# A change to a kernel

A Trainium2 kernel in raw Bass. Each change is traced through the code before it is run; then its result is given, and at the end why.

## The inputs

The reference program's inputs, by name, type and shape:

~~~text
L0_attn_x: float32 [2, 512, 512]
L0_attn_in_proj_w: float32 [18560, 512]
L0_attn_conv_w: float32 [10240, 1, 4]
L0_attn_conv_b: float32 [10240]
L0_attn_dt_bias: float32 [128]
L0_attn_A_log: float32 [128]
L0_attn_D: float32 [128]
L0_attn_norm_w: float32 [8192]
L0_attn_out_proj_w: float32 [512, 8192]
L0_ffn_W: float32 [512, 512]
L0_ffn_b: float32 [512]
L0_ffn_A: float32 [16, 16, 512]
L0_ffn_B: float32 [16, 512, 16]
L0_ffn_probs: float32 [16]
~~~

## The kernel

This version passes the check below. Parts that the changes do not touch are left out, as marked.

~~~python
from contextlib import ExitStack
import numpy as np
import concourse.bass as bass
from concourse import mybir
F32 = mybir.dt.float32
F32R = mybir.dt.float32r
ALU = mybir.AluOpType
ACT = mybir.ActivationFunctionType
BATCH, SEQ, HID = 2, 512, 512
HEADS, HEAD_DIM, STATE, GROUPS, TAPS = 128, 64, 128, 8, 4
INTER = HEADS * HEAD_DIM
P = 128
CHUNKS = SEQ // P
LATER = CHUNKS - 1
KT = HID // P
UNITS = INTER // GROUPS // P
# ... lines 17 to 19 left out
ALL = GROUPS * UNITS
GROUP_TILES = 2 + 2 * UNITS
NEXT_B, NEXT_C = 12, 15
# ... lines 23 to 29 left out
def reached(eng, semaphore, value):
    if not isinstance(value, int) or value > 0:
        eng.wait_ge(semaphore, value)
# ... lines 33 to 35 left out
def unit(g, last, j):
# ... lines 37 to 40 left out
    return None if last else (g + 1, j - UNITS, UNITS * g + j)
# ... lines 42 to 47 left out
def splits_of(g, last, j):
    ahead = unit(g, last, j + 2)
    first = {4: [(g, NEXT_B)], 5: [(g, NEXT_C)]}.get(j, []) if not last else []
    return first + ([(ahead[0], place(ahead[0], ahead[1]) + i) for i in range(2)] if ahead else [])
def emptied(k, c):
    return CHUNKS * (k - 2) + c + 1
def flushed(j):
    return [(j - 2 - j % 2 + i) % RING for i in range(2)]
def build(nc, x, w_in, w_dt, conv_bc, unit_cols, dt_bias, a_log, w_out, w_dense, lora_a, lora_b, probs,
          bias, out):
    scratch = lambda name, shape: nc.dram_tensor(name, shape, F32, kind="Internal").ap()
    sums_dram = scratch("sums_dram", [BATCH * ALL, PAIR * SEQ])
    grown_dram = scratch("grown_dram", [BATCH * ALL, PAIR * SEQ])
# ... lines 61 to 65 left out
    with ExitStack() as ctx:
        sb = lambda name, shape, dt=F32: ctx.enter_context(nc.sbuf_tensor(name, shape, dt))
        psum = lambda name, shape: ctx.enter_context(nc.psum_tensor(name, shape, F32))
        banks = (psum("x_bank", [P, BATCH, SEQ]), psum("g_bank", [P, BATCH, SEQ]), psum("d_bank", [P, BATCH, SEQ]),
                 psum("turn_bank", [P, SEQ]), psum("state_bank", [P, SEQ]))
        mean_col = sb("mean_col", [P, 2])
        eps_col = sb("eps_col", [P, 1])
        tap_bc, cols = sb("tap_bc", [P, 2, TAPS + 1]), sb("cols", [P, UNITS, TAPS + 3])
# ... lines 74 to 76 left out
        ident, causal = sb("ident", [P, P]), sb("causal", [P, P])
        buffers = (sb("raw", [P, RAW, KT, P]), sb("w_high", [P, SPLIT, KT, P], F32R),
                   sb("w_low", [P, SPLIT, KT, P], F32R), tap_bc, cols, sb("bc_conv", [P, 2, BATCH, SEQ]))
# ... lines 80 to 82 left out
        counts = tuple(sem(n) for n in ("w_high_ready", "w_low_ready", "projected", "bc_tap0_ready", "bc_tap_chain",
                                        "bc_conv_ready"))
        prologue(nc, banks, x_high, x_low, mixed, ident, causal, mean_col, eps_col, buffers, loads, counts, x_tokens,
                 w_dt, dt_bias, a_log, w_dense, lora_a, lora_b, probs, w_in, conv_bc, unit_cols, dense_dram,
                 sums_dram, grown_dram, table_dram, chunk_dram)
        mixer(nc, banks, x_high, x_low, mixed, ident, causal, mean_col, eps_col, buffers, loads, counts, w_in,
              conv_bc, unit_cols, w_out, bias, dense_dram, sums_dram, grown_dram, table_dram, chunk_dram,
              out_tokens)
def prologue(nc, banks, x_high, x_low, mixed, ident, causal, mean_col, eps_col, buffers, loads, counts, x_tokens, w_dt,
             dt_bias, a_log, w_dense, lora_a, lora_b, probs, w_in, conv_bc, unit_cols, dense_dram, sums_dram,
             grown_dram, table_dram, chunk_dram):
    raw, w_high, w_low, tap_bc, cols, bc_conv = buffers
    raw_in, tap_bc_in, cols_in, stored, dense_stored = loads
    w_high_ready, w_low_ready, projected, bc_tap0_ready, bc_tap_chain, bc_conv_ready = counts
    x_bank, g_bank, d_bank, turn_bank, state_bank = banks
    bank = [x_bank[:, 0], x_bank[:, 1], g_bank[:, 0], g_bank[:, 1], d_bank[:, 0], d_bank[:, 1], turn_bank[:], state_bank[:]]
    TB = BATCH * CHUNKS
    ER = lora_a.shape[0] // P
    TURNS = 4
    lora_bank = [bank[i] for i in (2, 3, 6, 7)]
    with ExitStack() as ctx:
        sb = lambda name, shape, dt=F32: ctx.enter_context(nc.sbuf_tensor(name, shape, dt))
# ... lines 105 to 180 left out
        def _(pool):
            pool.memset(ident[:], 0.0).then_inc(ident_ready, 1)
# ... lines 183 to 187 left out
            pool.affine_select(out=ident[:], in_=ident[:], compare_op=ALU.not_equal, fill=1.0, base=0,
# ... lines 189 to 196 left out
        def _(pe):
            pe.wait_ge(ident_ready, 6)
            def turn_x(tb):
# ... lines 200 to 202 left out
                for k in range(KT):
                    mm = pe.transpose(bank[tb % TURNS][:, k * P:(k + 1) * P], xn[:, tb % 2, k * P:(k + 1) * P],
                                      ident[:])
                mm.then_inc(turned, 1)
            def dt_of(b):
                pe.wait_ge(low_ready, CHUNKS * (b + 1))
                for k in range(KT):
                    pe.matmul(bank[4 + b][:], wdt_high[:, k], x_high[:, b, k], start=(k == 0), stop=False)
                    pe.matmul(bank[4 + b][:], wdt_high[:, k], x_low[:, b, k], start=False, stop=False)
                    mm = pe.matmul(bank[4 + b][:], wdt_low[:, k], x_high[:, b, k], start=False, stop=(k == KT - 1))
                mm.then_inc(dt_product, 1)
            def lora(k):
                for r in range(ER):
                    mm = pe.matmul(lora_bank[k][:], la[:, r, k * P:(k + 1) * P], lb[:, r], start=(r == 0),
                                   stop=(r == ER - 1))
                mm.then_inc(lora_product, 1)
            def project(t, b):
                to = bank[BATCH * t + b]
                pe.wait_ge(w_low_ready, t + 1)
                if t == 1:
                    pe.wait_ge(dense_ready, 2)
                for k in range(KT):
                    pe.matmul(to, w_high[:, t, k], x_high[:, b, k], start=(k == 0), stop=False)
                    pe.matmul(to, w_high[:, t, k], x_low[:, b, k], start=False, stop=False)
                    mm = pe.matmul(to, w_low[:, t, k], x_high[:, b, k], start=False, stop=(k == KT - 1))
                mm.then_inc(projected, 1)
            def turn_table(i):
# ... lines 230 to 234 left out
                for c in range(CHUNKS):
                    mm = pe.transpose(bank[4 + i % 2][:, c * P:(c + 1) * P], src[:, b, c * P:(c + 1) * P], ident[:])
                mm.then_inc(table_turned, 1)
# ... lines 238 to 246 left out
            project(0, 0)
            project(0, 1)
            turn_table(0)
            turn_table(1)
            project(1, 0)
            for i in range(2, 6):
                turn_table(i)
            project(1, 1)
        @block.scalar
        def _(s):
# ... lines 257 to 259 left out
            def high_of(tb):
                b, c = tb // CHUNKS, tb % CHUNKS
                s.wait_ge(turned, tb + 1)
                s.activation(x_high[:, b, :, c * P:(c + 1) * P],
                             bank[tb % TURNS][:].rearrange("p (k t) -> p k t", k=KT),
                             ACT.Copy).then_inc(high_ready, 1)
# ... lines 266 to 278 left out
            for tb in range(TB + 2):
# ... lines 280 to 283 left out
                if tb == 4:
                    s.wait_ge(small_in, 48)
                    s.activation(wdt_high[:], wdt[:], ACT.Copy).then_inc(wdt_ready, 1)
            s.activation(a_neg[:], alog[:], ACT.Exp).then_inc(a_exp_ready, 1)
            s.wait_ge(lora_in, 48)
            for r in range(ER):
                s.activation(lb[:, r], lb[:, r], ACT.Copy, scale=pr[:, r:r + 1]).then_inc(lora_ready, 1)
            for t in range(SPLIT):
                s.wait_ge(raw_in[t], 16)
                s.activation(w_high[:, t], raw[:, t], ACT.Copy).then_inc(w_high_ready, 1)
# ... lines 294 to 301 left out
            s.activation(bc_conv[:, 0], x_bank[:], ACT.Identity, scale=tap_bc[:, 0, TAPS - 1:TAPS],
                         bias=tap_bc[:, 0, TAPS:TAPS + 1]).then_inc(bc_tap0_ready, 1)
            for b in range(BATCH):
# ... lines 305 to 312 left out
                s.activation(chunk_decay[:, b], grown[:, b, P - 1::P], ACT.Copy).then_inc(chunk_ready, 1)
        @block.vector
        def _(v):
# ... lines 316 to 424 left out
            for i in range(1, TAPS):
                if i > 1:
                    v.wait_ge(bc_tap_chain, i - 1)
                v.scalar_tensor_tensor(out=bc_conv[:, 0, :, i:], in0=x_bank[:, :, 0:SEQ - i],
                                       scalar=tap_bc[:, 0, TAPS - 1 - i:TAPS - i], in1=bc_conv[:, 0, :, i:],
                                       op0=ALU.mult, op1=ALU.add)\
                 .then_inc(bc_tap_chain if i < TAPS - 1 else bc_conv_ready, 1)
# ... lines 432 to 436 left out
def mixer(nc, banks, x_high, x_low, mixed, ident, causal, mean_col, eps_col, buffers, loads, counts, w_in, conv_bc,
          unit_cols, w_out, bias, dense_dram, sums_dram, grown_dram, table_dram, chunk_dram, out_tokens):
    x_bank, g_bank, d_bank, turn_bank, state_bank = banks
    out_bank = [x_bank[:, 0], x_bank[:, 1], d_bank[:, 0], d_bank[:, 1]]
    raw, w_high, w_low, tap_bc, cols, bc_conv = buffers
    raw_in, tap_bc_in, cols_in, tables_stored, dense_stored = loads
    w_high_ready, w_low_ready, projected, bc_tap0_ready, bc_tap_chain, bc_conv_ready = counts
    TB = BATCH * CHUNKS
    DT, SUMS, DECAY = range(3)
    with ExitStack() as ctx:
        sb = lambda name, shape, dt=F32: ctx.enter_context(nc.sbuf_tensor(name, shape, dt))
# ... lines 448 to 457 left out
        grown = sb("grown_rows", [P, BATCH, LATER, P])
        xdecay = sb("xdecay", [P, BATCH, LATER, PAIR, HEAD_DIM])
        state = sb("state", [P, BATCH, LATER, PAIR, HEAD_DIM])
        b_tok = sb("b_tok", [P, BATCH, LATER, STATE])
# ... lines 462 to 464 left out
        d_col, norm_col = cols[:, :, TAPS + 1], cols[:, :, TAPS + 2]
# ... lines 466 to 470 left out
        names = ("gate_ready", "hs_ready", "turned", "xdt_ready", "xdecay_ready", "relu_ready", "exp_ready",
                 "scores_ready", "diag_done", "states_added", "state_link", "state_ready", "carried", "skip_added",
                 "carry_scaled", "y_sum", "y_ready", "y_high_ready", "y_low_ready", "squared", "square_added",
                 "out_high_ready", "out_low_ready", "tap0_ready", "tap_chain", "conv_ready")
        (gate_ready, hs_ready, turned, xdt_ready, xdecay_ready, relu_ready, exp_ready, scores_ready, diag_done,
         states_added, state_link, state_ready, carried, skip_added, carry_scaled, y_sum, y_ready, y_high_ready,
         y_low_ready, squared, square_added, out_high_ready, out_low_ready, tap0_ready, tap_chain,
         conv_ready) = (sem(n) for n in names)
        (bc_silu, b_turned, b_tok_ready, bc_product, bc_ready, c_ready, var_done, std_ready, rstd_ready, out_done,
         added, mixed_ready) = (
            sem(n) for n in ("bc_silu", "b_turned", "b_tok_ready", "bc_product", "bc_ready", "c_ready", "var_done",
                             "std_ready", "rstd_ready", "out_done", "added", "mixed_ready"))
        dense, dense_high, dense_low = x_high[:, 0].bitcast(F32), x_low[:, 0], x_high[:, 0]
        bias_row = bc_conv[:, 0, 0]
        xn = hs[:, 0]
        xt_high, xt_low = w_high[:, 0:2], w_low[:, 0:2]
        xn_bank, product_bank = [g_bank[:, 0], g_bank[:, 1]], [turn_bank[:], state_bank[:]]
# ... lines 488 to 500 left out
        def _(sp):
# ... lines 502 to 505 left out
            def load_out(k, s):
                reached(sp, out_low_ready, k - 1)
                sp.dma_start(out_raw[:, s], w_out[k]).then_inc(out_raw_in[s], 16)
            def load_sums(k, s, b):
                reached(sp, diag_done, BATCH * (k - 2) + b + 1)
                sp.dma_start(scores[:, s, b].rearrange("p r c l -> p (r c l)"),
                             sums_dram[b * ALL + k].partition_broadcast(P)).then_inc(sums_in[s][b], 16)
            def load_grown(k, b):
                reached(sp, y_sum, BATCH * (k - 1) + b + 1)
                rows = grown_dram[b * ALL + k].rearrange("(r n) -> r n", r=PAIR)
# ... lines 516 to 518 left out
            def load_tables(g, b, half):
                used = BATCH * (UNITS * (g - 1) + (half + 1) * HALF)
                reached(sp, relu_ready, used)
                reached(sp, xdt_ready, used)
                reached(sp, xdecay_ready, used)
                sp.dma_start(tables[:, b, half].rearrange("p k h c -> p (k h c)"), table_dram[b, :, 2 * g + half])\
                  .then_inc(tables_in[b][half], 16)
                reached(sp, state_ready, used)
# ... lines 527 to 530 left out
            def load_cols(g, half):
                reached(sp, y_low_ready, UNITS * (g - 1) + (half + 1) * HALF)
                sp.dma_start(cols[:, half * HALF:(half + 1) * HALF].rearrange("p q k -> p (q k)"),
                             unit_cols[2 * g + half]).then_inc(cols_in[half], 16)
            def body(g, last):
                for j in range(UNITS):
                    k = UNITS * g + j
                    ahead, second = unit(g, last, j + 1), unit(g, last, j + 2)
                    if j + 1 < UNITS:
                        splits = splits_of(g, last, j + 1)
                    else:
                        splits = [] if last else splits_of(g + 1, False, 0)
# ... lines 543 to 550 left out
                    if j == 2 and not last:
                        sp.wait_ge(bc_conv_ready, 2 * g + 2)
                        sp.dma_start(tap_bc[:].rearrange("p t k -> p (t k)"), conv_bc[g + 1]).then_inc(tap_bc_in, 16)
                    if j == 5 and not last:
# ... lines 555 to 559 left out
                    if second:
                        for b in range(BATCH):
                            load_sums(second[2], j % 2, b)
# ... lines 563 to 567 left out
                    if last and j == UNITS - 1:
                        sp.wait_ge(b_turned, BATCH * GROUPS)
# ... lines 570 to 591 left out
        def _(pe):
            def project(g, at, b, to):
                n, slot = tile_number(g, at), (2 + at) % SPLIT
                if b == 0:
                    pe.wait_ge(w_low_ready, n + 1)
                for k in range(KT):
                    pe.matmul(to, w_high[:, slot, k], x_high[:, b, k], start=(k == 0), stop=False)
                    pe.matmul(to, w_high[:, slot, k], x_low[:, b, k], start=False, stop=False)
                    mm = pe.matmul(to, w_low[:, slot, k], x_high[:, b, k], start=False, stop=(k == KT - 1))
                mm.then_inc(projected, 1)
            def states(k, b):
                pe.wait_ge(xdecay_ready, BATCH * k + b + 1)
                reached(pe, carry_scaled, BATCH * k + b)
                for c in range(LATER):
                    mm = pe.matmul(state_bank[:, c * P:(c + 1) * P], b_tok[:, b, c],
                                   xdecay[:, b, c].rearrange("p r d -> p (r d)"), start=True, stop=True)
                mm.then_inc(states_added, 1)
            def diagonal(k, s, b):
                pe.wait_ge(scores_ready, BATCH * k + b + 1)
                pe.wait_ge(xdt_ready, BATCH * k + b + 1)
                for c in range(CHUNKS):
                    for r in range(PAIR):
                        mm = pe.matmul(d_bank[r * HEAD_DIM:(r + 1) * HEAD_DIM, b, c * P:(c + 1) * P],
                                       xdt[:, b, c, r], scores[:, s, b, r, c], start=True, stop=True)
                mm.then_inc(diag_done, 1)
            def carry(k, b):
                pe.wait_ge(state_ready, BATCH * k + b + 1)
                for c in range(LATER):
                    mm = pe.matmul(state_bank[:, c * P:(c + 1) * P], state[:, b, c].rearrange("p r d -> p (r d)"),
                                   c_feat[:, b, (c + 1) * P:(c + 2) * P], start=True, stop=True)
                mm.then_inc(carried, 1)
            def turn_hs(k, s, b):
                pe.wait_ge(hs_ready, k + 1)
                for c in range(CHUNKS):
                    mm = pe.transpose(turn_bank[:, c * P:(c + 1) * P], hs[:, s, b, c * P:(c + 1) * P], ident[:])
                mm.then_inc(turned, 1)
            def bc_of(b):
                for c in range(CHUNKS):
                    at = slice(c * P, (c + 1) * P)
                    mm = pe.matmul(g_bank[:, b, at], bc_conv[:, 0, b, at], bc_conv[:, 1, b, at], start=True, stop=True)
# ... lines 632 to 638 stand in the diff
                    b, at = tb // CHUNKS, slice(tb % CHUNKS * P, (tb % CHUNKS + 1) * P)
                    mm = pe.matmul(turn_bank[:, 2 * tb:2 * tb + 2], square_sum[:, b, at], mean_col[:], start=True,
                                   stop=True)
                mm.then_inc(var_done, 1)
            def out_product(j, c):
                b, slots = j % 2, flushed(j)
                at = slice(c * P, (c + 1) * P)
                for i, q in enumerate(slots):
                    pe.matmul(out_bank[c], y_high[:, q, b, at], out_high[:, q], start=(i == 0), stop=False)
                    pe.matmul(out_bank[c], y_high[:, q, b, at], out_low[:, q], start=False, stop=False)
                    mm = pe.matmul(out_bank[c], y_low[:, q, b, at], out_high[:, q], start=False, stop=(i == 1))
                mm.then_inc(out_done, 1)
            def turn_xn(tb):
                pe.wait_ge(xn_ready, tb + 1)
                if tb >= 2:
                    pe.wait_ge(xt_ready, tb - 1)
                for k in range(KT):
                    mm = pe.transpose(xn_bank[tb % 2][:, k * P:(k + 1) * P], xn[:, tb % 2, k * P:(k + 1) * P],
                                      ident[:])
                mm.then_inc(xt_turned, 1)
            def product_of(tb):
# ... lines 660 to 665 left out
                for k in range(KT):
                    high, low = xt_high[:, tb % 2, k], xt_low[:, tb % 2, k]
                    pe.matmul(to, high, dense_high[:, k], start=(k == 0), stop=False)
                    pe.matmul(to, high, dense_low[:, k], start=False, stop=False)
                    mm = pe.matmul(to, low, dense_high[:, k], start=False, stop=(k == KT - 1))
                mm.then_inc(product, 1)
            def body(g, last):
                for j in range(UNITS + 2 if last else UNITS):
                    k, s = UNITS * g + j, j % 2
                    now, ahead = unit(g, last, j), unit(g, last, j + 1)
                    turn_over = j == UNITS - 1 and not last
                    flush = not (isinstance(g, int) and k < 2)
                    x_at = place(ahead[0], ahead[1]) if ahead else None
                    if turn_over:
                        pe.wait_ge(bc_silu, 2 * (g + 2))
                        pe.wait_ge(gate_ready, BATCH * (k + 1))
                        bc_of(0)
# ... lines 683 to 729 stand in the diff
                        for c in (0, 1):
                            if ahead:
                                pe.wait_ge(conv_ready, k + 2)
# ... lines 733 to 773 stand in the diff
            over_groups(pe, body)
            turn_xn(0)
            turn_xn(1)
            product_of(0)
            for tb in range(2, TB):
                turn_xn(tb)
                product_of(tb - 1)
            product_of(TB - 1)
        @block.scalar
        def _(s):
            def high_part(g, at):
                n, slot = tile_number(g, at), (2 + at) % SPLIT
                s.wait_ge(raw_in[slot], 16 * (n // RAW + 1) if isinstance(n, int) else
# ... lines 787 to 793 stand in the diff
                col = table_of(SUMS, b, q)
                for r in range(PAIR):
                    for c in range(CHUNKS):
# ... lines 797 to 802 stand in the diff
                if q % HALF == 0:
                    s.wait_ge(cols_in[q // HALF], 16 * (g + 1))
                s.wait_ge(projected, BATCH * (tile_number(g, place(g, q)) + 1))
                reached(s, skip_added, k - 1)
                s.activation(hs[:, q % 2], x_bank[:], ACT.Identity, scale=cols[:, q, TAPS - 1:TAPS],
                             bias=cols[:, q, TAPS:TAPS + 1]).then_inc(tap0_ready, 1)
            def bc_tap0(g, t):
                s.wait_ge(tap_bc_in, 16 * (g + 2))
                s.wait_ge(projected, BATCH * (tile_number(g, (NEXT_B, NEXT_C)[t]) + 1))
                s.activation(bc_conv[:, t], g_bank[:], ACT.Identity, scale=tap_bc[:, t, TAPS - 1:TAPS],
                             bias=tap_bc[:, t, TAPS:TAPS + 1]).then_inc(bc_tap0_ready, 1)
            def silu_hs(k, i):
                s.wait_ge(conv_ready, k + 1)
                s.activation(hs[:, i], hs[:, i], ACT.Silu).then_inc(hs_ready, 1)
            def silu_bc(g, t):
                s.wait_ge(bc_conv_ready, 2 * g + t + 1)
                s.activation(bc_conv[:, t], bc_conv[:, t], ACT.Silu).then_inc(bc_silu, 1)
# ... lines 820 to 829 stand in the diff
                reached(s, carried, BATCH * UNITS * g)
                s.activation(c_feat[:], bc_conv[:, 1], ACT.Copy).then_inc(c_ready, 1)
            def finish(g, q, k):
                s.wait_ge(y_ready, BATCH * (k + 1))
                reached(s, out_done, CHUNKS * (k - 2))
                s.activation(y_high[:, q % RING], y[:], ACT.Copy, scale=norm_col[:, q:q + 1]).then_inc(y_high_ready, 1)
                if q == 0:
                    reached(s, var_done, g)
                    s.activation(square_sum[:], y[:], ACT.Square).then_inc(squared, 1)
                else:
                    s.activation(gate[:, q % 2], y[:], ACT.Square).then_inc(squared, 1)
            def group_std(done):
                s.wait_ge(var_done, done)
                reached(s, rstd_ready, done - 1)
                s.activation(g_std[:], turn_bank[:, 0:2 * TB:2], ACT.Sqrt, bias=eps_col[:]).then_inc(std_ready, 1)
            def norm_std(b):
                s.wait_ge(mean_ready, b + 1)
                at = slice(b * CHUNKS, (b + 1) * CHUNKS)
                s.activation(std[:, at], moments[:, at, 1], ACT.Sqrt, bias=eps_col[:]).then_inc(ln_std_ready, 1)
            def body(g, last):
                for j in range(UNITS + 1 if last else UNITS):
                    k = UNITS * g + j
                    prev, now, ahead, second = (unit(g, last, j + i) for i in range(-1, 3))
                    splits = splits_of(g, last, j) if now else []
                    early = isinstance(g, int) and g == 0
                    if now and j == 0:
# ... lines 856 to 874 stand in the diff
                        group_std(g + j // UNITS)
                    if ahead:
                        silu_hs(k + 1, (j + 1) % 2)
                        if j in (5, 6) and not last:
                            silu_bc(g + 1, j - 5)
# ... lines 880 to 891 stand in the diff
                            s.activation(dense_high[:, i], dense[:, i], ACT.Copy).then_inc(dense_high_ready, 1)
            high_part(0, 1)
            s.wait_ge(projected, BATCH * 2)
            s.activation(bc_conv[:, 1], g_bank[:], ACT.Identity, scale=tap_bc[:, 1, TAPS - 1:TAPS],
# ... lines 896 to 915 stand in the diff
                if tb == 3:
                    norm_std(1)
                s.wait_ge(xt_turned, tb + 1)
                if tb >= 2:
                    s.wait_ge(product, tb - 1)
                s.activation(xt_high[:, tb % 2].rearrange("p k t -> p (k t)"), xn_bank[tb % 2], ACT.Copy)\
                 .then_inc(xt_high_ready, 1)
        @block.vector
        def _(v):
            def tap(i, g, q, k):
                if i == 1:
                    v.wait_ge(tap0_ready, k + 1)
                else:
                    v.wait_ge(tap_chain, (TAPS - 2) * k + i - 1)
                v.scalar_tensor_tensor(out=hs[:, q % 2, :, i:], in0=x_bank[:, :, 0:SEQ - i],
                                       scalar=cols[:, q, TAPS - 1 - i:TAPS - i], in1=hs[:, q % 2, :, i:],
                                       op0=ALU.mult, op1=ALU.add).then_inc(tap_chain if i < TAPS - 1 else conv_ready, 1)
            def bc_tap(i, m, t):
                if i == 1:
                    v.wait_ge(bc_tap0_ready, m + 1)
                else:
                    v.wait_ge(bc_tap_chain, (TAPS - 2) * m + i - 1)
                v.scalar_tensor_tensor(out=bc_conv[:, t, :, i:], in0=g_bank[:, :, 0:SEQ - i],
                                       scalar=tap_bc[:, t, TAPS - 1 - i:TAPS - i], in1=bc_conv[:, t, :, i:],
                                       op0=ALU.mult, op1=ALU.add)\
                 .then_inc(bc_tap_chain if i < TAPS - 1 else bc_conv_ready, 1)
# ... lines 942 to 946 left out
            def score(g, q, k, b):
                if q == 0:
                    v.wait_ge(bc_ready, g + 1)
                v.wait_ge(exp_ready, BATCH * k + b + 1)
                at = scores[:, q % 2, b].rearrange("p r c l -> p r (c l)")
                v.tensor_tensor(at, at, bc[:, b].rearrange("p c l -> p (c l)").unsqueeze(1)
                                .to_broadcast([P, PAIR, SEQ]), ALU.mult).then_inc(scores_ready, 1)
            def carried_state(g, q, k, b):
                u = BATCH * k + b
                if q % HALF == 0:
                    v.wait_ge(chunk_in[b][q // HALF], 16 * (g + 1))
                v.wait_ge(states_added, u + 1)
                reached(v, carried, u - 1)
                v.tensor_copy(state[:, b, 0].rearrange("p r d -> p (r d)"), state_bank[:, 0:P]).then_inc(state_link, 1)
                for c in range(1, LATER):
                    v.wait_ge(state_link, u * (LATER - 1) + c)
                    for r in range(PAIR):
                        at = c * P + r * HEAD_DIM
                        op = v.scalar_tensor_tensor(
                            out=state[:, b, c, r], in0=state[:, b, c - 1, r],
                            scalar=chunk_tab[:, b, PAIR * q + r, c:c + 1], in1=state_bank[:, at:at + HEAD_DIM],
                            op0=ALU.mult, op1=ALU.add)
                    op.then_inc(state_link if c < LATER - 1 else state_ready, 1)
            def carry_part(k, b):
                u = BATCH * k + b
                v.wait_ge(carried, u + 1)
                v.wait_ge(grown_in[b], 32 * (k + 1))
                rows = grown[:, b].rearrange("p c l -> p (c l)")
                v.tensor_tensor(rows, state_bank[:, 0:LATER * P], rows, ALU.mult).then_inc(carry_scaled, 1)
            def skip(q, k):
                v.wait_ge(diag_done, BATCH * (k + 1))
                reached(v, squared, k)
                v.scalar_tensor_tensor(out=y[:], in0=hs[:, q % 2], scalar=d_col[:, q:q + 1], in1=d_bank[:],
                                       op0=ALU.mult, op1=ALU.add).then_inc(skip_added, 1)
            def add_carry(k, b):
                u = BATCH * k + b
                v.wait_ge(carry_scaled, u + 1)
                v.wait_ge(skip_added, k + 1)
                v.tensor_tensor(y[:, b, P:], y[:, b, P:], grown[:, b].rearrange("p c l -> p (c l)"), ALU.add)\
                 .then_inc(y_sum, 1)
            def to_heads(g, q, k, b):
                if q % HALF == 0:
                    v.wait_ge(tables_in[b][q // HALF], 16 * (g + 1))
                v.wait_ge(turned, BATCH * k + b + 1)
                reached(v, diag_done, BATCH * (k - 1) + b + 1)
                reached(v, xdecay_ready, BATCH * (k - 1) + b + 1)
                col = table_of(DT, b, q).rearrange("p r c -> p c r")
                v.tensor_tensor(xdt[:, b], turn_bank[:].rearrange("p (c r d) -> p c r d", c=CHUNKS, r=PAIR),
                                col.unsqueeze(3).to_broadcast([P, CHUNKS, PAIR, HEAD_DIM]), ALU.mult)\
                 .then_inc(xdt_ready, 1)
            def keep_bc(g):
                v.wait_ge(bc_product, BATCH * (g + 1))
                v.tensor_tensor(bc[:].rearrange("p b c l -> p (b c) l"),
                                g_bank[:].rearrange("p b (c l) -> p (b c) l", c=CHUNKS),
                                causal[:].unsqueeze(1).to_broadcast([P, TB, P]), ALU.mult).then_inc(bc_ready, 1)
            def add_outs(g, j, cs):
                k, b = UNITS * g + j, j % 2
                for c in cs:
                    to = acc[:, CHUNKS * b + c]
                    v.wait_ge(out_done, CHUNKS * (k - 2) + c + 1)
                    if j % UNITS in (2, 3):
                        v.tensor_copy(to, out_bank[c]).then_inc(added, 1)
                    else:
                        v.wait_ge(added, emptied(k - 2, c))
                        v.tensor_tensor(to, out_bank[c], to, ALU.add).then_inc(added, 1)
            def normed_out(done, at):
                v.wait_ge(added, emptied(UNITS * done + at // CHUNKS, at % CHUNKS))
                v.scalar_tensor_tensor(out=mixed[:, at], in0=acc[:, at], scalar=g_rstd[:, at:at + 1],
                                       in1=mixed[:, at], op0=ALU.mult, op1=ALU.add).then_inc(mixed_ready, 1)
            def group_rstd(done):
                v.wait_ge(std_ready, done)
                reached(v, mixed_ready, TB * (done - 1))
                v.reciprocal(g_rstd[:], g_std[:]).then_inc(rstd_ready, 1)
                v.wait_ge(rstd_ready, done)
# ... lines 1021 to 1046 left out
                 .then_inc(xt_ready, 1)
            def result(tb):
                v.wait_ge(product, tb + 1)
                v.wait_ge(biased, tb + 1)
                v.tensor_tensor(mixed[:, tb], product_bank[tb % 2], mixed[:, tb], ALU.add).then_inc(ready, 1)
            def body(g, last):
                for j in range(UNITS):
                    k = UNITS * g + j
                    prev, now, ahead = (unit(g, last, j + i) for i in range(-1, 2))
                    turn_over, takes_bc = j == UNITS - 1 and not last, j in (5, 6) and not last
                    early = isinstance(g, int) and g == 0
                    flush = not (early and j < 2)
                    to_heads(g, j, k, 1)
                    if turn_over:
                        keep_bc(g + 1)
# ... lines 1062 to 1098 stand in the diff
                bc_tap(i, 1, 1)
            for i in range(1, TAPS):
                tap(i, 0, 0, 0)
            keep_bc(0)
            to_heads(0, 0, 0, 0)
            score(0, 0, 0, 0)
            score(0, 0, 0, 1)
            over_groups(v, body)
            y_low_part(UNITS - 1, ALL - 1)
            group_rstd(GROUPS)
            add_outs(GROUPS - 1, UNITS, range(CHUNKS))
            for at in range(CHUNKS):
                normed_out(GROUPS, at)
            norm_stats(0)
            norm_stats_end(0)
            normed(0)
            normed(1)
            add_outs(GROUPS - 1, UNITS + 1, range(CHUNKS))
# ... lines 1117 to 1133 left out
        def _(pool):
# ... lines 1135 to 1139 left out
            def add_squares(g, q, k):
# ... lines 1141 to 1143 left out
                reached(pool, square_added, (UNITS - 1) * g + q - 1)
                pool.tensor_tensor(square_sum[:], square_sum[:], gate[:, q % 2], ALU.add).then_inc(square_added, 1)
            def gated(q, k, b):
                u = BATCH * k + b
                pool.wait_ge(y_sum, u + 1)
                pool.wait_ge(gate_ready, u + 1)
                pool.tensor_tensor(y[:, b], y[:, b], gate[:, q % 2, b], ALU.mult).then_inc(y_ready, 1)
            def decayed(q, k, b):
                u = BATCH * k + b
                pool.wait_ge(xdt_ready, u + 1)
                reached(pool, states_added, u - 1)
                col = table_of(DECAY, b, q)[:, :, 0:LATER].rearrange("p r c -> p c r")
                pool.tensor_tensor(xdecay[:, b], xdt[:, b, 0:LATER],
                                   col.unsqueeze(3).to_broadcast([P, LATER, PAIR, HEAD_DIM]), ALU.mult)\
                    .then_inc(xdecay_ready, 1)
            def body(g, last):
                for j in range(UNITS):
                    k = UNITS * g + j
                    prev, ahead = unit(g, last, j - 1), unit(g, last, j + 1)
                    splits = splits_of(g, last, j)
                    decayed(j, k, 1)
                    if prev:
                        add_squares(*prev)
# ... lines 1167 to 1181 left out
            add_squares(GROUPS - 1, UNITS - 1, ALL - 1)
# ... lines 1183 to 1190 left out
def kernel(**inputs):
# ... lines 1192 to 1206 left out
    taps = np.concatenate([a["attn_conv_w"][:, 0], a["attn_conv_b"][:, None]], 1).reshape(-1, P, TAPS + 1)
# ... lines 1208 to 1229 left out
~~~

## The check

Each version is built for the chip and then run in the instruction-level simulator with its race detector on. The run must end, and the outputs must be finite and agree with the reference within bounds. A version can fail by a data race, a semaphore race, a deadlock, NaN or inf, wrong values, a read of memory that it has not written, or a refusal by the build. The simulator fills memory that was never written with NaN and refuses most reads of bytes that still belong to an earlier tile.

## Change 1, to the kernel above

~~~diff
--- before.py
+++ after.py
@@ -632,7 +632,7 @@
                 mm.then_inc(bc_product, 1)
             def turn_b(b):
                 for c in range(LATER):
-                    mm = pe.transpose(turn_bank[:, c * P:(c + 1) * P], bc_conv[:, 0, b, c * P:(c + 1) * P], ident[:])
+                    mm = pe.transpose(g_bank[:, b, c * P:(c + 1) * P], bc_conv[:, 0, b, c * P:(c + 1) * P], ident[:])
                 mm.then_inc(b_turned, 1)
             def var_of():
                 for tb in range(TB):
@@ -683,47 +683,31 @@
                         bc_of(1)
                     if ahead:
                         pe.wait_ge(conv_ready, k + 1)
-                        reached(pe, added, emptied(k - 1, 0))
-                        project(ahead[0], x_at, 0, x_bank[:, 0])
+                        for b in range(BATCH):
+                            reached(pe, added, emptied(k - 1, b))
+                            project(ahead[0], x_at, b, x_bank[:, b])
+                        pe.wait_ge(gate_ready, BATCH * (k + 1))
+                        if j in (5, 6) and not last:
+                            pe.wait_ge(bc_conv_ready, 2 * (g + 1) + j - 4)
+                        if turn_over:
+                            pe.wait_ge(bc_ready, g + 2)
+                        if j == 0:
+                            pe.wait_ge(b_tok_ready, g + 1)
+                        for b in range(BATCH):
+                            project(ahead[0], x_at + 1, b, g_bank[:, b])
+                    if j in (0, UNITS) and flush:
+                        done = g + j // UNITS
+                        pe.wait_ge(square_added, (UNITS - 1) * done)
+                        pe.wait_ge(xdt_ready, BATCH * (k + 1) if now else BATCH * ALL)
+                        var_of()
                     if now:
-                        if j == 0:
-                            pe.wait_ge(b_tok_ready, BATCH * (g + 1))
                         states(k, 0)
-                    if turn_over:
-                        pe.wait_ge(xdt_ready, BATCH * (k + 1))
-                        turn_b(0)
-                    if ahead:
-                        reached(pe, added, emptied(k - 1, 1))
-                        project(ahead[0], x_at, 1, x_bank[:, 1])
-                    if now:
                         for b in range(BATCH):
                             reached(pe, added, emptied(k - 1, 2 + b))
                             diagonal(k, s, b)
                         if j == 0:
                             pe.wait_ge(c_ready, g + 1)
                         carry(k, 0)
-                    if j in (0, UNITS) and flush:
-                        done = g + j // UNITS
-                        pe.wait_ge(square_added, (UNITS - 1) * done)
-                        pe.wait_ge(xdt_ready, BATCH * (k + 1) if now else BATCH * ALL)
-                        var_of()
-                    if ahead:
-                        pe.wait_ge(gate_ready, BATCH * k + 1)
-                        if j in (5, 6) and not last:
-                            pe.wait_ge(bc_conv_ready, 2 * (g + 1) + j - 4)
-                        if turn_over:
-                            pe.wait_ge(bc_ready, g + 2)
-                        project(ahead[0], x_at + 1, 0, g_bank[:, 0])
-                    if now:
-                        states(k, 1)
-                    if turn_over:
-                        pe.wait_ge(b_tok_ready, BATCH * (g + 1) + 1)
-                        turn_b(1)
-                    if ahead:
-                        pe.wait_ge(gate_ready, BATCH * k + 2)
-                        project(ahead[0], x_at + 1, 1, g_bank[:, 1])
-                    if now:
-                        carry(k, 1)
                     if flush:
                         pe.wait_ge(y_low_ready, k - j % 2)
                         pe.wait_ge(out_low_ready, k - j % 2)
@@ -733,41 +717,48 @@
                             else:
                                 pe.wait_ge(added, emptied(k - 1, c))
                             out_product(j, c)
+                    if j in (4, 5) and not last:
+                        for b in range(BATCH):
+                            pe.wait_ge(gate_ready, BATCH * (k + 1) + b + 1)
+                            project(g, (NEXT_B, NEXT_C)[j - 4], b, g_bank[:, b])
+                    if now:
+                        states(k, 1)
+                    if turn_over:
+                        pe.wait_ge(gate_ready, BATCH * (k + 2))
+                        turn_b(0)
+                        turn_b(1)
                     if ahead:
-                        if turn_over:
-                            pe.wait_ge(b_tok_ready, BATCH * (g + 1) + 2)
-                        elif j == 0:
+                        if j == 0:
                             reached(pe, std_ready, g)
                         pe.wait_ge(xdt_ready, BATCH * (k + 1))
                         turn_hs(k + 1, (j + 1) % 2, 0)
-                    extra = {4: NEXT_B, 5: NEXT_C}.get(j) if not last else None
-                    for c in (2, 3):
-                        if extra is not None:
-                            pe.wait_ge(gate_ready, BATCH * (k + 1) + c - 1)
-                            project(g, extra, c - 2, g_bank[:, c - 2])
-                        if flush:
-                            if now:
-                                pe.wait_ge(skip_added, k + 1)
-                            else:
-                                pe.wait_ge(added, emptied(k - 1, c))
-                            out_product(j, c)
+                    if flush:
+                        if now:
+                            pe.wait_ge(skip_added, k + 1)
+                        else:
+                            pe.wait_ge(added, emptied(k - 1, 2))
+                        out_product(j, 2)
+                    if now:
+                        carry(k, 1)
+                    if flush:
+                        if not now:
+                            pe.wait_ge(added, emptied(k - 1, 3))
+                        out_product(j, 3)
                     if ahead:
                         pe.wait_ge(xdt_ready, BATCH * (k + 1) + 1)
                         turn_hs(k + 1, (j + 1) % 2, 1)
             pe.wait_ge(bc_conv_ready, 1)
             for b in range(BATCH):
                 project(0, 0, b, x_bank[:, b])
-            pe.wait_ge(bc_silu, 1)
-            turn_b(0)
             pe.wait_ge(bc_silu, 2)
             for b in range(BATCH):
                 bc_of(b)
-            pe.wait_ge(b_tok_ready, 1)
-            turn_b(1)
             pe.wait_ge(bc_ready, 1)
             for b in range(BATCH):
                 project(0, 1, b, g_bank[:, b])
-            pe.wait_ge(b_tok_ready, 2)
+            pe.wait_ge(gate_ready, BATCH)
+            turn_b(0)
+            turn_b(1)
             turn_hs(0, 0, 0)
             pe.wait_ge(xdt_ready, 1)
             turn_hs(0, 0, 1)
@@ -787,7 +778,7 @@
                           16 * (GROUP_TILES // RAW * g + (2 + at) // RAW + 1))
                 reached(s, projected, BATCH * (n + 1 - SPLIT))
                 s.activation(w_high[:, slot], raw[:, slot], ACT.Copy).then_inc(w_high_ready, 1)
-            def decays(k, g, q, b):
+            def differences(k, g, q, b):
                 if q % HALF == 0:
                     s.wait_ge(tables_in[b][q // HALF], 16 * (g + 1))
                 s.wait_ge(sums_in[q % 2][b], 16 * (HALF * g + q // 2 + 1))
@@ -797,6 +788,7 @@
                         at = scores[:, q % 2, b, r, c]
                         op = s.activation(at, at, ACT.Relu, bias=col[:, r, c:c + 1], scale=-1.0)
                 op.then_inc(relu_ready, 1)
+            def decays(k, q, b):
                 s.wait_ge(relu_ready, BATCH * k + b + 1)
                 s.activation(scores[:, q % 2, b], scores[:, q % 2, b], ACT.Exp, scale=-1.0).then_inc(exp_ready, 1)
             def tap0(g, q, k):
@@ -820,10 +812,10 @@
             def silu_gate(g, q, k, b):
                 s.wait_ge(projected, BATCH * tile_number(g, place(g, q) + 1) + b + 1)
                 s.activation(gate[:, q % 2, b], g_bank[:, b], ACT.Silu).then_inc(gate_ready, 1)
-            def keep_b(g, b):
-                s.wait_ge(b_turned, BATCH * g + b + 1)
-                reached(s, states_added, BATCH * (UNITS * g - 1) + b + 1)
-                s.activation(b_tok[:, b].rearrange("p c n -> p (c n)"), turn_bank[:, 0:LATER * P], ACT.Copy)\
+            def keep_b(g):
+                s.wait_ge(b_turned, BATCH * (g + 1))
+                reached(s, states_added, BATCH * UNITS * g)
+                s.activation(b_tok[:].rearrange("p b c n -> p b (c n)"), g_bank[:, :, 0:LATER * P], ACT.Copy)\
                  .then_inc(b_tok_ready, 1)
             def keep_c(g):
                 s.wait_ge(bc_silu, 2 * g + 2)
@@ -856,19 +848,18 @@
                         keep_c(g)
                     if j in (5, 6) and not last:
                         bc_tap0(g, j - 5)
-                    if prev:
-                        finish(*prev)
-                    if j == UNITS - 1 and not last:
-                        keep_b(g + 1, 0)
                     if now:
                         s.wait_ge(out_raw_in[j % 2], 16 * (HALF * g + j // 2 + 1))
                         reached(s, out_done, CHUNKS * (k - 2))
                         s.activation(out_high[:, j % RING], out_raw[:, j % 2], ACT.Copy).then_inc(out_high_ready, 1)
                     for at in splits[:1]:
                         high_part(*at)
+                    if prev:
+                        finish(*prev)
                     if ahead:
-                        decays(k + 1, ahead[0], ahead[1], 1)
+                        differences(k + 1, ahead[0], ahead[1], 1)
                         tap0(*ahead)
+                        decays(k + 1, ahead[1], 1)
                     for at in splits[1:2]:
                         high_part(*at)
                     if j in (0, UNITS) and not (early and j == 0):
@@ -880,12 +871,13 @@
                         for b in range(BATCH):
                             reached(s, square_added, (UNITS - 1) * prev[0] + prev[1] if prev else 0)
                             silu_gate(*ahead, b)
-                    if j == UNITS - 1 and not last:
-                        keep_b(g + 1, 1)
                     for at in splits[2:]:
                         high_part(*at)
                     if second:
-                        decays(k + 2, second[0], second[1], 0)
+                        differences(k + 2, second[0], second[1], 0)
+                        decays(k + 2, second[1], 0)
+                    if j == UNITS - 1 and not last:
+                        keep_b(g + 1)
                     if last and j == UNITS - 1:
                         s.wait_ge(dense_in, 16)
                         for i in range(KT):
@@ -896,20 +888,21 @@
                          bias=tap_bc[:, 1, TAPS:TAPS + 1]).then_inc(bc_tap0_ready, 1)
             high_part(0, 2)
             silu_bc(0, 0)
+            silu_bc(0, 1)
             for b in range(BATCH):
                 s.wait_ge(tables_stored[b], TABLE_STORES)
             s.wait_ge(dense_stored, 16)
-            keep_b(0, 0)
             tap0(0, 0, 0)
             high_part(0, 3)
-            silu_bc(0, 1)
-            keep_b(0, 1)
             silu_hs(0, 0)
             for b in range(BATCH):
                 silu_gate(0, 0, 0, b)
+            keep_b(0)
             for b in range(BATCH):
-                decays(0, 0, 0, b)
-            decays(1, 0, 1, 0)
+                differences(0, 0, 0, b)
+                decays(0, 0, b)
+            differences(1, 0, 1, 0)
+            decays(1, 1, 0)
             over_groups(s, body)
             norm_std(0)
             for tb in range(TB):
@@ -1062,37 +1055,33 @@
                     if takes_bc:
                         for i in range(1, TAPS):
                             bc_tap(i, 2 * (g + 1) + j - 5, j - 5)
-                        carried_state(*now, 0)
-                    elif ahead:
+                    if ahead:
                         score(ahead[0], ahead[1], k + 1, 0)
                     if prev:
                         y_low_part(prev[1], prev[2])
-                    if not takes_bc:
-                        carried_state(*now, 0)
                     if not early:
                         for at in {1: (0, 1), 2: (2, 3, 4), 3: (5, 6, 7)}.get(j, ()):
                             normed_out(g, at)
                     if ahead:
-                        tap(1, *ahead)
-                        tap(2, *ahead)
-                    carry_part(k, 0)
-                    if ahead:
-                        tap(3, *ahead)
-                    carried_state(*now, 1)
-                    skip(j, k)
-                    add_carry(k, 0)
-                    if takes_bc:
-                        score(ahead[0], ahead[1], k + 1, 0)
+                        for i in range(1, TAPS):
+                            tap(i, *ahead)
+                    carried_state(*now, 0)
                     if ahead:
                         score(ahead[0], ahead[1], k + 1, 1)
+                    skip(j, k)
+                    carry_part(k, 0)
+                    add_carry(k, 0)
+                    if flush:
+                        add_outs(g, j, (0, 1))
+                    carried_state(*now, 1)
+                    if ahead:
+                        to_heads(ahead[0], ahead[1], k + 1, 0)
+                    if flush:
+                        add_outs(g, j, (2,))
                     carry_part(k, 1)
                     add_carry(k, 1)
                     if flush:
-                        add_outs(g, j, (0, 1))
-                    if ahead:
-                        to_heads(ahead[0], ahead[1], k + 1, 0)
-                    if flush:
-                        add_outs(g, j, (2, 3))
+                        add_outs(g, j, (3,))
                     if j == 0 and not early:
                         group_rstd(g)
             for i in range(1, TAPS):
~~~

### Trace

**Step 1. The hunks in order.**
- PE `turn_b`: the target moves from `turn_bank` to `g_bank[:, b]`, columns 0..383.
- PE `body`: both x halves are projected first, then both gate halves, then `var_of`, `states(k,0)`, the diagonals and `carry(k,0)`. `b_tok_ready` is now waited as `g + 1`.
- PE `body`, second part: NEXT_B/NEXT_C projection, `states(k,1)`, both `turn_b`, `turn_hs(...,0)`, out 2, `carry(k,1)`, out 3, `turn_hs(...,1)`.
- PE opening: the `turn_b` pair moves behind `gate_ready` 2.
- ACT: `decays` splits into `differences` and `decays`. `keep_b(g)` becomes one read of both g banks.
- ACT `body`: `out_high` and the first split precede `finish`. `keep_b` moves to the end of j = 7.
- ACT opening: reordered.
- DVE `body`: scores, taps, `carried_state`, `skip`, `carry_part`, `to_heads` and `add_outs` are reordered.

**Step 2. PE opening.**
ACT runs `silu_bc(0,0)` and `silu_bc(0,1)`, giving `bc_silu` = 2. PE `bc_of` writes `g_bank` after that, and `bc_silu` 2 implies the C taps have finished with the bank. DVE `keep_bc(0)` gives `bc_ready` 1, and only then is gate 0 projected.

DVE reaches `keep_bc(0)` after `tap(i,0,0,0)`, which needs `tap0(0,0,0)`. ACT issues that after the stores, and nothing printed makes it wait for PE work beyond x0. `silu_gate` gives `gate_ready` 2, then `turn_b` twice gives `b_turned` 2, then `keep_b(0)` passes. Its `states_added` target is 0. The opening closes.

**Step 3. Could a transpose land on g data still in use?**
At j = 7 PE first waits `gate_ready, BATCH * (k + 1)` and writes `bc_of`. It waits `bc_ready, g + 2` before gate k+1, then `gate_ready, BATCH * (k + 2)` before `turn_b`. With k = 7 that is 18, both halves of gate 8 read.

The next `g_bank` writer is j = 0's gate projection, behind `b_tok_ready, g + 1`. `keep_b` increments once per group: for group 1 the value is 2 and the wait is 2. No overlap remains.

**Step 4. `b_tok` reuse and counts.**
`keep_b(1)` waits `b_turned` 4 and `states_added` 16, that is, every state product through k = 7, b = 1. `states(8,0)` comes after the `b_tok_ready` wait, and j = 0 always has `ahead`. SP's `b_turned` 16 matches 8 groups of two. `bc_conv` is rewritten at j = 5 by ACT, which already waited for `b_turned`; `bc_of` precedes `turn_b`, and matmuls complete in program order.

The operand shapes agree: input `[P,2,384]`, output `p b (c n)` = `[P,2,384]`. ScalarE may read PSUM, and `bc_tap0` likewise takes both banks. A 4-byte transpose output has no pairing problem.

**Step 5. Is there a cycle in a middle trip, k = 3?**
PE needs `conv_ready` 4 and `added` 1, 2 from the preceding trip, then `gate_ready` 8. `states(3,0)` needs `carry_scaled` 6, from the end of DVE's k = 2 trip. The diagonals need `scores_ready` 7, 8, from the preceding trip, and `added` 3, 4.

DVE does `score(4,0)` (`exp_ready` 9, ACT's preceding trip), y_low, the taps of 4, then `carried_state(3,0)`. `carry(3,0)` follows. `score(4,1)` needs `exp_ready` 10, which ACT gives after `finish(2)` and `tap0(4)`. `skip` needs `diag_done` 8 and `squared` 3: both come earlier. `carry_part(3,0)` frees `state_bank` for `states(3,1)`, whose wait is `carry_scaled` 7.

Out 0 and 1 need `conv_ready` 5, already issued. `carried_state(3,1)` follows them on DVE. `to_heads(4,0)` needs `turned` 9, and PE's `turn_hs(4,0)` precedes out 2. Then `add_outs` (2), `carry_part(3,1)` after PE `carry(3,1)`, and `add_outs` (3) after out 3. The two queues interleave without a cycle.

**Step 6. d_bank at k = 1, where nothing flushes.**
`diagonal(1)` overwrites what `skip(0)` reads. `states(1,0)` waits `carry_scaled` 2, which `carry_part(0,1)` issues behind `skip(0)` on DVE, a strict FIFO; `add_carry(0,0)` between them also waited for `skip_added` 1. Later trips have `skip_added, k + 1` before out 2, which covers out 3 too.

**Step 7. `var_of` moved ahead of `states`.**
At k = 8 it waits `square_added` 7, which needs `finish(7)` in ACT's j = 0 trip. ACT comes to it after `keep_c` (`carried` 16), `out_high` (`out_done` 24) and a split. PE's preceding trip ends with all of these. `xdt_ready` 18 frees `turn_bank`; `std_ready` guards the next `turn_hs`. The trip at j = 8 uses `xdt_ready` 128, the full total.

**Step 8. ACT waits brought forward.**
Slots imply SPLIT = 3: the opening converts at = 1, 2, 3 next. Does the first split at j = 5 (NEXT_C, n = 17) wait for something `finish(4)` enables? It needs tile 14, NEXT_B, projected in PE's j = 4 trip behind gate 5's silu. `finish(4)` is not involved. The second split at j = 4, n = 15, needs tile 12, x5, projected at that trip's start. Both close.

`keep_b` at the end of j = 7 needs `states(7,1)`, whose DVE chain uses only earlier ACT work. `differences(k+2,0)` needs `diag_done` 2k+1 through SP, and the diagonals are earlier too.

**Step 9. The bc taps.**
At j = 5, gate 6 waits `bc_conv_ready` 2g+3, the B taps. DVE does them right after `to_heads(k,1)`, which needs the preceding trip's `turned`, and behind ACT's `bc_tap0`. At j = 7 `score(8,0)` waits `bc_ready` g+2, incremented just before by `keep_bc`.

**Step 10. NEXT_B against the pool queue.**
At j = 4 this projection now precedes `carry(k,1)`. Suppose the pool's low part of tile 12 sat behind `gated(k,1)`: that needs `y_sum` 2k+2, so `carry(k,1)`, and a cycle would form. The pool's order at lines 1167 to 1181 is left out, so this stays unresolved and cannot support a fault.

**Step 11. Split activation and ends.**
`differences` increments `relu_ready` in the order (k+1,1), (k+2,0), and `decays` waits for exactly that count before reading. `decays(1, 1, 0)` has k = 1, q = 1, b = 0, correct for slot 1. At j = 8 and 9 outs 2 and 3 wait `emptied(k - 1, 2)` and `(…, 3)`, and x-bank products wait for their own counts.

**Step 12. Weighing.**
No printed line yields a race or a cycle. The riskiest new access is `turn_b` into `g_bank`, closed by `gate_ready, BATCH * (k + 2)` before it and `b_tok_ready, g + 1` after it. The residual risk is the unprinted pool order. The forecast is a pass.

Verdict before the run: it passes the check (chance of passing: 83 in 100).

### Result

The version passed the check. It also gave the right result on a Trainium2 chip.

## Why change 1 passed

A near version failed with a data race:

~~~text
PsumBankConflict: PSUM bank conflict (core 0): PE WRITE(g_bank) and the earlier Activation READ(g_bank) both use PSUM bank 2, partitions 0-31, and nothing orders them: the earlier instruction is Activation instruction #56 and engine PE is only synchronized with Activation instructions through #55.
Prior Instruction I-11298 : ACT Activation wait:S[b_turned]>=2 out=[dt.float32@b_tok_set:[[768, 128], [1, 768]]] in=[dt.float32@g_bank_set:[[1024, 128], [512, 2], [1, 384]], 0, 1, 0] func=ActivationFunctionType.Copy  update:S[b_tok_ready]++1
[cut]
~~~

From that version to this one:

~~~diff
--- before.py
+++ after.py
@@ -692,4 +692,6 @@
                         if turn_over:
                             pe.wait_ge(bc_ready, g + 2)
+                        if j == 0:
+                            pe.wait_ge(b_tok_ready, g + 1)
                         for b in range(BATCH):
                             project(ahead[0], x_at + 1, b, g_bank[:, b])
@@ -700,6 +702,4 @@
                         var_of()
                     if now:
-                        if j == 0:
-                            pe.wait_ge(b_tok_ready, g + 1)
                         states(k, 0)
                         for b in range(BATCH):
~~~

The riskiest access is the gate projection at j = 0. `turn_b` now writes `g_bank`, and `keep_b` reads both halves of it on the Scalar engine. `project(ahead[0], x_at + 1, b, g_bank[:, b])` is the next write to that bank.

The PE's other wait there, `pe.wait_ge(gate_ready, BATCH * (k + 1))`, needs 2 at k = 0. The two opening `silu_gate` calls, issued before `keep_b(0)`, already give that. The line that orders the pair is `pe.wait_ge(b_tok_ready, g + 1)` ahead of the projection, because `keep_b` raises `b_tok_ready` when it completes.

The near version had the same wait after the projections, just before `states(k, 0)`. That protected `b_tok` but not the bank. Its message names Activation #56, a Copy from `g_bank` with `S[b_turned]>=2` and `b_tok_ready` ++1, which is `keep_b(0)`. The PE was synchronized only through #55, likely the second `silu_gate`. The message gives the write only as `g_bank`, bank 2; likely it is the first gate projection at j = 0.

The deciding rule comes from the message: two engines on one PSUM bank and partitions need an order. The Trainium skill's PSUM page agrees, asking for a guard by bank × quadrant and giving a hardware error for a collision. The near version on a chip is not run.

The trace in hindsight. The forecast was right. Step 3 decided it: the next `g_bank` writer stands "behind `b_tok_ready, g + 1`", needing 2 at k = 8, and `keep_b(1)` makes that the second increment. Step 2 covers the opening. No step that bears on the verdict is false. Step 10 calls NEXT_B's tile 12, which is its place in the group; in the numbering of step 8 it is tile 14. Step 8 inferred SPLIT and the tile numbers from printed calls, since their definitions are left out. Step 10 rested on the unprinted pool order; the pass shows that no cycle forms there.

To carry over. When a transpose result moves to another PSUM bank, list that bank's next writer and check that its wait covers the evacuation read itself. A wait placed after that write, just before the consumer of the copied SBUF data, or one on an earlier read of the bank, does not order that write.
